# Toeplitz convolution, cross attention and two routed expert layers on residual rows

A Trainium2 kernel in raw Bass, and a series of changes to it. Each change is traced through the code, then its result is given.

Five engine programs run inside one block and are ordered only by semaphores, many of them kept per layer in `L[n]`. Each expert layer walks its weight tiles, 12 in layer 0 and 47 in layer 1. Tile t is loaded by DMA into `w_raw` slot t % 2, ScalarE copies it to `w_hi`, and GpSimd (the opening tiles) or VectorE writes the remainder to `w_lo`, so that TensorE forms each product in three passes. TensorE's gate and up results go to banks 0 to 3 and its down products accumulate in banks 4 to 7, while ScalarE and VectorE form the hidden rows between them. Routing weights are transposed into `combT`, stored to DRAM and read back as broadcast rows, and the attention between the two layers uses the same pattern of counted increments and waits.

## The inputs

The reference program's inputs, by name, type and shape:

~~~text
x: float32 [8, 128, 256]
ctx_2048: float32 [8, 128, 256]
g_xattn: float32 [2]
g_ffn: float32 [2]
L0_xattn_ssm_kernel: float32 [16, 256]
L0_xattn_D: float32 [16]
L0_ffn_w_gate: float32 [256, 8]
L0_ffn_w_gate_up: float32 [8, 256, 256]
L0_ffn_w_down: float32 [8, 128, 256]
L0_ffn_w_sh_gate_up: float32 [256, 1024]
L0_ffn_w_sh_down: float32 [512, 256]
L1_ffn_w_router: float32 [256, 32]
L1_ffn_corr_bias: float32 [32]
L1_ffn_gate_w: float32 [32, 256, 176]
L1_ffn_up_w: float32 [32, 256, 176]
L1_ffn_down_w: float32 [32, 176, 256]
L1_ffn_sh_gate_w: float32 [256, 352]
L1_ffn_sh_up_w: float32 [256, 352]
L1_ffn_sh_down_w: float32 [352, 256]
~~~

## The kernel

This version passes the check below. Parts that the changes do not touch are left out, as marked.

~~~python
from contextlib import ExitStack
import numpy as np
import concourse.bass as bass
from concourse import mybir
from concourse.alu_op_type import AluOpType as ALU
F32 = mybir.dt.float32
F32R = mybir.dt.float32r
BF16 = mybir.dt.bfloat16
U32 = mybir.dt.uint32
ACT = mybir.ActivationFunctionType
AX = mybir.AxisListType
P = 128
B, S, D = 8, 128, 256
T = B * S
KT = D // P
HALF = 512
NHALF = T // HALF
HB = HALF // S
A_HEADS, A_HD = 16, 8
C_HEADS, C_HD = 16, 16
TH = P // C_HD
HQ = 4
NQ = C_HEADS // HQ
TOEP = 4
EPS = 1e-5
RSQRT_MAGIC = 0x5F3759DF
MASK = -10000.0 * C_HD ** 0.5
LOWEST = -3.0e38
EXPERTS = [8, 32]
TOPK = [2, 6]
GROUPS, GSIZE, TOPG = 8, 4, 4
HID = [128, 176]
SHARED = [4, 3]
ROUTED = [E * M // P for E, M in zip(EXPERTS, HID)]
NT = [s + r for s, r in zip(SHARED, ROUTED)]
CHUNK = 16
GU = 2 * KT * P
WCOLS = GU + D
def build(nc, a, out):
    with ExitStack() as ctx:
        def sb(name, shape, dt=F32):
            return ctx.enter_context(nc.sbuf_tensor(name, shape, dt))
        def sem(name):
            return ctx.enter_context(nc.semaphore(name))
        X = sb("X", [P, B, D])
# ... lines 46 to 58 left out
        V = sb("V", [P, B, C_HEADS, C_HD + 1])
        KBD = sb("KBD", [P, B, KT, TH, S])
# ... lines 61 to 70 left out
        ARENA = 15 * 1024
        arena = sb("arena", [P, ARENA])
        at = [0]
        def take(*shape):
            n = int(np.prod(shape))
            v = arena[:, at[0]:at[0] + n]
            at[0] += n
            assert at[0] <= ARENA, at[0]
            if len(shape) == 1:
                return v
            names = "abcd"[:len(shape)]
            return v.rearrange(f"p ({' '.join(names)}) -> p {' '.join(names)}", **dict(zip(names, shape)))
# ... lines 83 to 115 left out
        psum = ctx.enter_context(nc.psum_tensor("psum", [P, 8, HALF], F32))
# ... lines 117 to 126 left out
        xt_ready = sem("xt_ready")
        xt_out = sem("xt_out")
        xlo_ready = sem("xlo_ready")
        kv_ready, conv_done, prod_ready, conv_out = (sem(n) for n in
            ("kv_ready", "conv_done", "prod_ready", "conv_out"))
        oT_ready = sem("oT_ready")
        x_new = sem("x_new")
        names = ("logits", "logits_kept", "router_in", "router_act", "comb_ready", "comb_T", "comb_copied",
                 "comb_out", "whi_gu", "whi_d", "first_lo", "wlo_gu", "wlo_d", "gu_done", "down_done", "silu_done",
                 "sc_done", "h_done", "hhi_done", "hlo_done", "y_bank", "y_copied", "yT_ready", "x_full")
        L = [{name: sem(f"{name}{n}") for name in names} for n in range(2)]
        w_in = [[sem(f"w_in{n}_{k}") for k in range(2)] for n in range(2)]
        c_in = [[sem(f"c_in{n}_{k}") for k in range(2)] for n in range(2)]
        (xr_ready, q_T, q_out, s_ready, mx_ready, sm_ready, exp_done, pt_ready, pt_out, pv_ready, o_out) = (
            sem(n) for n in ("xr_ready", "q_T", "q_out", "s_ready", "mx_ready", "sm_ready", "exp_done",
                             "pt_ready", "pt_out", "pv_ready", "o_out"))
        c_stats = sem("c_stats")
        comb_rest = sem("comb_rest")
        out_done = sem("out_done")
        comb_dram = [nc.dram_tensor("comb_rows0", (EXPERTS[0], T), F32, kind="Internal").ap(),
                     nc.dram_tensor("comb_rows1", (ROUTED[1] * P // CHUNK, T), F32, kind="Internal").ap()]
        lag_dram = nc.dram_tensor("lag_rows_dram", (A_HEADS, P + D), F32, kind="Internal").ap()
        def over(ap, *shape):
            return ap.unsqueeze(len(ap.shape)).broadcast_to([*ap.shape, shape[0]])
        XBANK = [[[5, 6], [7, 4]], [[2, 3], [5, 6]]]
        LOGITS = [5, 4]
        routed_pairs = [ROUTED[n] // 2 for n in range(2)]
        def turn(t, h):
            return 2 * h + t + 1 if isinstance(t, int) and t < 2 else 2 * t + (h + 1)
        def turn_before(t, h):
            return turn(t - 1, h) if isinstance(t, int) else 2 * t + (h - 1)
        block = ctx.enter_context(nc.Block())
        @block.sync
        def _(sp):
            sp.dma_start(lag_rows[:, P:], a["lags"]).then_inc(in_lags, 16)
            sp.dma_start(skip[:], a["skip"].unsqueeze(1)).then_inc(in_lags, 16)
            sp.dma_start(kT, a["ctx_T_rev"]).then_inc(in_kT, 16)
            sp.wait_ge(lags_ready, 2)
            sp.dma_start(lag_dram, lag_rows[:]).then_inc(lags_out, 16)
            sp.wait_ge(lags_out, 16)
            toeplitz = bass.AP(lag_dram.tensor, lag_dram.offset + 1, [[1, P], [P + D, A_HEADS], [1, D]])
            def load_toep(h, k):
                sp.dma_start(toep[k], toeplitz[:, bass.ds(h, 1), :].rearrange("p o l -> p (o l)")).then_inc(in_toep[k], 16)
            for k in range(TOEP):
                load_toep(k, k)
            with sp.Fori(1, A_HEADS // TOEP) as i:
                for k in range(TOEP):
                    sp.wait_ge(conv_done, TOEP * i + (k + 1 - TOEP))
                    load_toep(TOEP * i + k, k)
            sp.wait_ge(pool_kbd0, 1)
            for h in range(TH):
                rows = slice(h * C_HD, (h + 1) * C_HD)
                for t in range(KT):
                    sp.dma_start(KBD[rows, :, t, h, :], a["ctx_T"][t, rows]).then_inc(in_kbd, 16)
            def expert_loads(n):
                q, R = L[n], ROUTED[n]
                def weights(t, k):
                    if isinstance(t, int) and t < 3:
                        sp.wait_ge(q["first_lo"], min(2 * t + 2, 5))
                    if not isinstance(t, int) or t >= 2:
                        sp.wait_ge(q["wlo_d"], t - 1)
                    sp.dma_start(w_raw[:, k, :], a[f"w{n}"][t + 2]).then_inc(w_in[n][k], 16)
                def combine(r, k):
                    if n == 0:
                        src = comb_dram[0][r].unsqueeze(0).broadcast_to([P, T])
                        sp.dma_start(cb[k], src).then_inc(c_in[n][k], 16)
                    else:
                        c = P // CHUNK
                        src = comb_dram[1][bass.ds(r * c, c), :].unsqueeze(1).broadcast_to([c, CHUNK, T])
                        sp.dma_start(cb[k], src).then_inc(c_in[n][k], 16)
                for t in range(2):
                    weights(t, t)
                sp.wait_ge(q["comb_copied"], 2)
                if n == 0:
                    sp.dma_start(comb_dram[0], combT[0:EXPERTS[0], :]).then_inc(q["comb_out"], 16)
                else:
                    rep = HID[1] // CHUNK
                    def store(e0, e1, done):
                        sp.dma_start(comb_dram[1][e0 * rep:e1 * rep].rearrange("(e c) t -> e c t", c=rep),
                                     combT[e0:e1, :].unsqueeze(1).broadcast_to([e1 - e0, rep, T])).then_inc(done, 16)
                    store(0, 2, q["comb_out"])
                weights(2, 0)
                sp.wait_ge(q["comb_out"], 16)
                for k in range(2):
                    combine(k, k)
                if n == 1:
                    store(2, EXPERTS[1], comb_rest)
                    sp.wait_ge(comb_rest, 16)
                for t in range(3, SHARED[n]):
                    weights(t, t % 2)
                with sp.Fori(0, routed_pairs[n] - 1) as i:
                    for k in range(2):
                        t = 2 * i + (SHARED[n] + k)
                        weights(t, (SHARED[n] + k) % 2)
                        sp.wait_ge(q["sc_done"], 4 * i + 2 * (k + 1))
                        combine(2 * i + (k + 2), k)
            expert_loads(0)
            sp.wait_ge(L[0]["wlo_d"], NT[0] - 2)
            for k in range(2):
                sp.dma_start(w_raw[:, k, :], a["w1"][k]).then_inc(w_in[1][k], 16)
            expert_loads(1)
            for q in range(B // 2):
                sp.wait_ge(x_new, 8 + q + 1)
                sp.dma_start(out[2 * q:2 * q + 2].rearrange("b s d -> s b d"), X[:, 2 * q:2 * q + 2, :]).then_inc(out_done, 16)
            sp.wait_ge(out_done, 16 * (B // 2))
        @block.gpsimd
        def _(pool):
            def diagonal(m, n):
                pool.memset(m[:], 0.0).then_inc(pool_const, 1)
                pool.wait_ge(pool_const, n)
                pool.affine_select(out=m[:], in_=m[:], compare_op=ALU.not_equal, fill=1.0,
                                   base=0, pattern=[[-1, P]], channel_multiplier=1).then_inc(pool_const, 1)
            diagonal(ident, 1)
            kT3 = kT.rearrange("p t b s -> p (t b) s")
            def key_value(h, k, first):
                if not first:
                    pool.wait_ge(conv_done, h - 1)
                src = kT3[:, :, bass.ds(h * A_HD, A_HD)]
                pool.tensor_tensor(kv[k], src.unsqueeze(3).broadcast_to([P, KT * B, A_HD, A_HD]),
                                   src.unsqueeze(2).broadcast_to([P, KT * B, A_HD, A_HD]), ALU.mult).then_inc(kv_ready, 1)
            pool.wait_ge(in_kT, 16)
            for k in range(2):
                key_value(k, k, True)
            with pool.Fori(1, A_HEADS // 2) as i:
                for k in range(2):
                    key_value(2 * i + k, k, False)
            def first_low(n, tiles):
                q = L[n]
                for t in tiles:
                    k = t % 2
                    for cols, high in ((slice(0, GU), q["whi_gu"]), (slice(GU, WCOLS), q["whi_d"])):
                        if t == 2 and high is q["whi_d"]:
                            continue
                        pool.wait_ge(high, t + 1)
                        pool.tensor_tensor(w_lo[k][:, cols], w_raw[:, k, cols], w_hi[k][:, cols].bitcast(F32),
                                           ALU.subtract).then_inc(q["first_lo"], 1)
            diagonal(ident_bf, 3)
            pool.memset(cmask[:], 0.0).then_inc(pool_const, 1)
            pool.wait_ge(pool_const, 5)
            pool.affine_select(out=cmask[:], in_=cmask[:], compare_op=ALU.is_ge, fill=MASK,
                               base=0, pattern=[[0, HQ], [-1, S]], channel_multiplier=1).then_inc(pool_const, 1)
            pool.wait_ge(in_V, 16)
            pool.memset(V[:, :, :, C_HD:], 1.0).then_inc(pool_v1, 1)
            first_low(0, range(2))
            pool.memset(KBD[:], 0.0).then_inc(pool_kbd0, 1)
            first_low(0, [2])
            first_low(1, range(3))
        @block.scalar
        def _(act):
            for h in range(NHALF):
                act.dma_start(X[:, h * HB:(h + 1) * HB, :],
                              a["x"][h * HB:(h + 1) * HB].rearrange("b s d -> s b d")).then_inc(in_x[h], 16)
            act.dma_start(gates[:], a["gates"].unsqueeze(0).broadcast_to([P, 4])).then_inc(in_gates, 16)
            act.wait_ge(in_toep[1], 16)
            for k in range(2):
                act.dma_start(w_raw[:, k, :], a["w0"][k]).then_inc(w_in[0][k], 16)
            for n in range(2):
                act.dma_start(wr[n][:], a[f"wr{n}"]).then_inc(in_small, 16)
            act.dma_start(bias1[:], a["bias1"].unsqueeze(0).broadcast_to([P, EXPERTS[1]])).then_inc(in_small, 16)
            act.dma_start(V[:], a["ctx_v"]).then_inc(in_V, 16)
            act.wait_ge(in_gates, 16)
# ... lines 288 to 291 left out
            def first_high(n):
                for t in range(2):
                    act.wait_ge(w_in[n][t], 16)
                    act.copy(w_hi[t][:, :GU], w_raw[:, t, :GU]).then_inc(L[n]["whi_gu"], 1)
                    act.copy(w_hi[t][:, GU:], w_raw[:, t, GU:]).then_inc(L[n]["whi_d"], 1)
            def experts(n, transposed):
                q, S0, N = L[n], SHARED[n], NT[n]
                def split_gu(t, k, landed=None):
                    act.wait_ge(w_in[n][k], 16 * (t // 2 + 1) if landed is None else landed)
                    act.wait_ge(q["gu_done"], turn(0, 1) if isinstance(t, int) and t == 2 else 2 * t - 2)
                    act.copy(w_hi[k][:, :GU], w_raw[:, k, :GU]).then_inc(q["whi_gu"], 1)
                def silu(t, h):
                    act.wait_ge(q["gu_done"], turn(t, h))
                    act.activation(sg[:, h * HALF:(h + 1) * HALF], bank[2 * h], ACT.Silu).then_inc(q["silu_done"], 1)
                def high(t, k, h):
                    cols = slice(h * HALF, (h + 1) * HALF)
                    act.wait_ge(q["h_done"], turn(t, h))
                    act.copy(h_hi[k][:, cols], hh[:, cols]).then_inc(q["hhi_done"], 1)
                def step(t, k, landed=None, last=False):
                    if not last:
                        split_gu(t + 1, 1 - k, landed)
                    act.wait_ge(q["down_done"], t - 1)
                    act.copy(w_hi[k][:, GU:], w_raw[:, k, GU:]).then_inc(q["whi_d"], 1)
                    for h in range(NHALF):
                        silu(t, h)
                    for h in range(NHALF):
                        high(t, k, h)
                def x_high(h):
                    for t in range(KT):
                        act.wait_ge(xt_ready, 4 * transposed + KT * h + t + 1)
                        act.copy(xT_hi[:, t, h * HALF:(h + 1) * HALF], bank[XBANK[n][h][t]]).then_inc(xt_out, 1)
                def x_whole(h):
                    for t in range(KT):
                        act.wait_ge(xlo_ready, 4 * (transposed - 1) + KT * h + t + 1)
                        act.copy(xT[:, t, h * HALF:(h + 1) * HALF], bank[XBANK[n][h][t]]).then_inc(q["x_full"], 1)
                x_high(0)
                x_whole(0)
                silu(0, 0)
                high(0, 0, 0)
                silu(1, 0)
                x_high(1)
                x_whole(1)
                high(1, 1, 0)
                silu(0, 1)
                high(0, 0, 1)
                split_gu(2, 0)
                E = EXPERTS[n]
                if n == 0:
                    act.wait_ge(q["router_in"], 1)
                    act.activation(rt[1][:, :, 0:E], rt[0][:, :, 0:E], ACT.Exp).then_inc(q["router_act"], 1)
                else:
                    act.wait_ge(q["logits"], 1)
                    act.activation(rt[1][:, :, 0:E], bank[LOGITS[n]][:, 0:B * E].rearrange("p (b e) -> p b e", b=B),
                                   ACT.Sigmoid).then_inc(q["logits_kept"], 1)
                silu(1, 1)
                high(1, 1, 1)
                step(2, 0)
                for h in range(NHALF):
                    act.wait_ge(q["comb_T"], h + 1)
                    act.copy(combT[0:E, h * HALF:(h + 1) * HALF], bank[h][0:E, :]).then_inc(q["comb_copied"], 1)
                for t in range(3, S0):
                    step(t, t % 2)
                with act.Fori(0, routed_pairs[n] - 1) as i:
                    for k in range(2):
                        step(2 * i + (S0 + k), (S0 + k) % 2, 16 * i + 16 * ((S0 + k + 1) // 2 + 1))
                step(N - 2, N % 2)
                step(N - 1, (N - 1) % 2, last=True)
                for h in range(NHALF):
                    for t in range(KT):
                        act.wait_ge(q["y_bank"], KT * h + t + 1)
# ... lines 362 to 364 left out
            def queries(b, k):
                act.wait_ge(q_T, b + 1)
                act.copy(qc[k], bank[6][:, 0:D].rearrange("p (t s) -> p t s", t=KT)).then_inc(q_out, 1)
            def exponentials(b, k, j):
                act.wait_ge(sm_ready, NQ * b + (j + 1))
                act.activation(Pm[k][j], Sm[j % 2], ACT.Exp, scale=C_HD ** -0.5).then_inc(exp_done, 1)
            def attend(b, k, last=False, ahead=True):
                for j in range(NQ):
                    act.wait_ge(pt_ready, NQ * b + (j + 1))
                    act.copy(PTs[j % 2], bank[4 + j % 2].rearrange("p (h s) -> p h s", h=HQ)).then_inc(pt_out, 1)
                    if not last:
                        exponentials(b + 1, 1 - k, j)
                    if j == 1 and ahead:
                        queries(b + 2, k)
# ... lines 379 to 392 left out
        def _(dve):
            class Chain:
                def __init__(self):
                    self.n = 0
                def add(self, ins):
                    ins.then_inc(dve_step, 1)
                    self.n += 1
                def wait(self):
                    dve.wait_ge(dve_step, self.n)
                def link(self, ins):
                    self.add(ins)
                    self.wait()
# ... lines 405 to 407 left out
            STEPS = 13
            def statistics_step(h, m):
# ... lines 410 to 426 left out
                else:
                    chain.add(dve.scalar_tensor_tensor(out=y, in0=t, scalar=1.5, in1=y, op0=ALU.add, op1=ALU.mult))
            def statistics(h, first=0, last=STEPS):
                for m in range(first, last):
                    statistics_step(h, m)
            def batch_statistics(b):
                chain.add(dve.bn_stats(bnst[:, b, :], X[:, b, :]))
            def norm_rows(b0, b1):
                chain.wait()
                for b in range(b0, b1):
                    dve.tensor_scalar(xh[:, b, :], X[:, b, :], mv[:, b, 0:1], rstd[:, b:b + 1],
                                      ALU.subtract, ALU.mult).then_inc(norm_ready, 1)
            q3 = qT.rearrange("p t (b s) -> p (t b) s", b=B)
            def weigh(h, k, first=False):
                dve.wait_ge(conv_done, h + 1)
                if not first:
                    dve.wait_ge(conv_out, h - 1)
                y = psum[:, 4 + 2 * k:6 + 2 * k, :].rearrange("p t (b j i) -> p (t b) j i", b=B, j=A_HD)
                q = q3[:, :, bass.ds(h * A_HD, A_HD)].unsqueeze(2).broadcast_to([P, KT * B, A_HD, A_HD])
                dve.tensor_tensor(prod[k], y, q, ALU.mult).then_inc(prod_ready, 1)
            def reduce(h, k):
                dve.wait_ge(prod_ready, h + 1)
                dve.tensor_reduce(oA[:, :, bass.ds(h * A_HD, A_HD)], prod[k], AX.X, ALU.add).then_inc(conv_out, 1)
# ... lines 450 to 468 left out
            def add_pair(q, ready, gate, before):
                dve.wait_ge(ready, q + 1)
                rows = X[:, 2 * q:2 * q + 2, :].rearrange("p b d -> p (b d)")
                dve.scalar_tensor_tensor(out=rows, in0=bank[q], scalar=tgates[:, gate:gate + 1], in1=rows,
                                         op0=ALU.mult, op1=ALU.add).then_inc(x_new, 1)
                if before < 8:
                    dve.wait_ge(x_new, before + q + 1)
                    for b in (2 * q, 2 * q + 1):
                        batch_statistics(b)
# ... lines 478 to 499 left out
            def softmax_in(q, E):
                logits = bank[LOGITS[0]][:, 0:B * E].rearrange("p (b e) -> p b e", b=B)
                dve.wait_ge(q["logits"], 1)
                link(dve.tensor_reduce(rs[0], logits, AX.X, ALU.max))
                dve.tensor_tensor(rt[0][:, :, 0:E], logits, over(rs[0], E), ALU.subtract).then_inc(q["router_in"], 1)
            def route0(q):
                E, K = EXPERTS[0], TOPK[0]
# ... lines 507 to 516 left out
            def groups1(q):
                E = EXPERTS[1]
                score, sfc = rt[1], rt[2]
                dve.wait_ge(q["logits_kept"], 1)
                link(dve.tensor_tensor(sfc, score, bias1[:].unsqueeze(1).broadcast_to([P, B, E]), ALU.add))
                pair = sfc.rearrange("p b (x y) -> p (b x) y", y=2)
                hi2, lo2 = (rt[k].rearrange("p b e -> p (b e)")[:, 0:B * GROUPS * 2] for k in (4, 5))
                chain.add(dve.tensor_tensor(hi2, pair[:, :, 0], pair[:, :, 1], ALU.max))
                chain.add(dve.tensor_tensor(lo2, pair[:, :, 0], pair[:, :, 1], ALU.min))
                chain.wait()
                hi2, lo2 = (v.rearrange("p (g y) -> p g y", y=2) for v in (hi2, lo2))
                t1, t2, t3 = (rt[k].rearrange("p b e -> p (b e)")[:, B * GROUPS * 2:B * GROUPS * 3] for k in (4, 5, 6))
                gs = rt[6].rearrange("p b e -> p (b e)")[:, 0:B * GROUPS]
                chain.add(dve.tensor_tensor(t1, hi2[:, :, 0], hi2[:, :, 1], ALU.max))
                chain.add(dve.tensor_tensor(t2, hi2[:, :, 0], hi2[:, :, 1], ALU.min))
                chain.add(dve.tensor_tensor(t3, lo2[:, :, 0], lo2[:, :, 1], ALU.max))
                chain.wait()
                link(dve.tensor_tensor(t2, t2, t3, ALU.max))
                link(dve.tensor_tensor(gs, t1, t2, ALU.add))
                top_mask(gs.rearrange("p (b g) -> p b g", b=B), GROUPS, TOPG, gmask)
                fill = rt[4].rearrange("p b e -> p (b e)")[:, 0:B * GROUPS]
                gm = gmask.rearrange("p b g -> p (b g)")
                link(dve.tensor_scalar(fill, gm, 1.0, -LOWEST, ALU.subtract, ALU.mult))
                s4 = sfc.rearrange("p b (g e) -> p (b g) e", e=GSIZE)
                link(dve.tensor_tensor(s4, s4, over(gm, GSIZE), ALU.mult))
                link(dve.tensor_tensor(s4, s4, over(fill, GSIZE), ALU.add))
            def route1(q):
                score, sfc, sel = rt[1], rt[2], rt[3]
                top_mask(sfc, EXPERTS[1], TOPK[1], sel)
                dve.tensor_tensor(comb, score, sel, ALU.mult).then_inc(q["comb_ready"], 1)
            def low(n, transposed, h):
                for t in range(KT):
                    cols = slice(h * HALF, (h + 1) * HALF)
                    dve.wait_ge(xt_out, 4 * transposed + KT * h + t + 1)
                    dve.tensor_tensor(xT_lo[:, t, cols], bank[XBANK[n][h][t]], xT_hi[:, t, cols].bitcast(F32),
                                      ALU.subtract).then_inc(xlo_ready, 1)
            def hidden(n, t, h, r=None):
                q, cols = L[n], slice(h * HALF, (h + 1) * HALF)
                dve.wait_ge(q["silu_done"], turn(t, h))
                if not isinstance(t, int) or t > 0:
                    dve.wait_ge(q["hlo_done"], turn_before(t, h))
                if r is None:
                    dve.tensor_tensor(hh[:, cols], sg[:, cols], bank[2 * h + 1], ALU.mult).then_inc(q["h_done"], 1)
                else:
                    index, slot, landed = r
                    if h == 0:
                        dve.wait_ge(c_in[n][slot], landed)
                    dve.tensor_tensor(hh[:, cols], sg[:, cols], cb[slot][:, cols], ALU.mult).then_inc(q["sc_done"], 1)
                    dve.wait_ge(q["sc_done"], 2 * index + (h + 1))
                    dve.tensor_tensor(hh[:, cols], hh[:, cols], bank[2 * h + 1], ALU.mult).then_inc(q["h_done"], 1)
            def hidden_low(n, t, k, h):
                q, cols = L[n], slice(h * HALF, (h + 1) * HALF)
                dve.wait_ge(q["hhi_done"], turn(t, h))
                dve.tensor_tensor(h_lo[k][:, cols], hh[:, cols], h_hi[k][:, cols].bitcast(F32),
                                  ALU.subtract).then_inc(q["hlo_done"], 1)
            def experts(n, transposed):
                q, S0, N = L[n], SHARED[n], NT[n]
                def split_gu(t, k):
                    dve.wait_ge(q["whi_gu"], t + 1)
                    dve.tensor_tensor(w_lo[k][:, :GU], w_raw[:, k, :GU], w_hi[k][:, :GU].bitcast(F32),
                                      ALU.subtract).then_inc(q["wlo_gu"], 1)
                def step(t, k, r=None, last=False):
                    if not last:
                        split_gu(t + 1, 1 - k)
                    dve.wait_ge(q["whi_d"], t + 1)
                    dve.tensor_tensor(w_lo[k][:, GU:], w_raw[:, k, GU:], w_hi[k][:, GU:].bitcast(F32),
                                      ALU.subtract).then_inc(q["wlo_d"], 1)
                    for h in range(NHALF):
                        hidden(n, t, h, r)
                    for h in range(NHALF):
                        hidden_low(n, t, k, h)
                hidden_low(n, 0, 0, 0)
                low(n, transposed, 1)
                hidden(n, 1, 0)
                hidden_low(n, 1, 1, 0)
                hidden(n, 0, 1)
                hidden_low(n, 0, 0, 1)
                if n == 0:
                    softmax_in(q, EXPERTS[0])
                else:
                    groups1(q)
                hidden(n, 1, 1)
                hidden_low(n, 1, 1, 1)
                (route0 if n == 0 else route1)(q)
                for t in range(2, S0):
                    step(t, t % 2)
                with dve.Fori(0, routed_pairs[n] - 1) as i:
                    for k in range(2):
                        step(2 * i + (S0 + k), (S0 + k) % 2, (2 * i + k, k, 16 * i + 16))
                for k in range(2):
                    step(N - 2 + k, (N + k) % 2, (ROUTED[n] - 2 + k, k, 16 * routed_pairs[n]), last=k == 1)
            def clear_counts():
                for c in counts[:, 0, :, 0:16], counts[:, 1, :, 0:16]:
                    chain.add(dve.memset(c, 0.0))
            clear_counts()
            dve.wait_ge(act_gates, 1)
# ... lines 613 to 623 left out
            def normed(b, k):
                dve.tensor_scalar(xr[k], X[:, bass.ds(b, 1), :].rearrange("p o d -> p (o d)"), mv[:, bass.ds(b, 1), 0:1].rearrange("p o c -> p (o c)"), rstd[:, bass.ds(b, 1)],
                                  ALU.subtract, ALU.mult).then_inc(xr_ready, 1)
            def less_maximum(b, j, first=False):
                scores = bank[j].rearrange("p (h s) -> p h s", h=HQ)
                dve.wait_ge(s_ready, NQ * b + (j + 1))
                dve.tensor_reduce(mx[j % 2], scores, AX.X, ALU.max).then_inc(mx_ready, 1)
                dve.wait_ge(mx_ready, NQ * b + (j + 1))
                if not (first and j < 2):
                    dve.wait_ge(exp_done, NQ * b + (j - 1))
                dve.tensor_tensor(Sm[j % 2], scores, over(mx[j % 2], S), ALU.subtract).then_inc(sm_ready, 1)
            def add_heads(b):
                o = bank[7][:, 0:C_HEADS * (C_HD + 1)].rearrange("p (h c) -> p h c", h=C_HEADS)
                dve.wait_ge(pv_ready, b + 1)
                dve.reciprocal(rC[0], o[:, :, C_HD]).then_inc(o_out, 1)
                dve.wait_ge(o_out, 4 * b + 1)
                dve.tensor_scalar(rC[1], rC[0], tgates[:, 1:2], None, ALU.mult).then_inc(o_out, 1)
                dve.wait_ge(o_out, 4 * b + 2)
                dve.tensor_tensor(oC, o[:, :, 0:C_HD], over(rC[1], C_HD), ALU.mult).then_inc(o_out, 1)
                dve.wait_ge(o_out, 4 * b + 3)
                xb = X[:, bass.ds(b, 1), :].rearrange("p o d -> p (o d)")
                dve.tensor_tensor(xb, xb, oC.rearrange("p h c -> p (h c)"), ALU.add).then_inc(o_out, 1)
                dve.wait_ge(o_out, 4 * b + 4)
                dve.bn_stats(bnst[:, bass.ds(b, 1), :].rearrange("p o c -> p (o c)"), xb).then_inc(c_stats, 1)
# ... lines 648 to 654 left out
            for q in range(2):
                add_pair(2 + q, y0, 2, 4)
                for j in (2 * q, 2 * q + 1):
                    less_maximum(0, j, first=True)
            def attend(b, k, first=False, last=False, ahead=True, half=None, steps=()):
                if ahead:
                    dve.wait_ge(q_out, b + 1)
                    normed(b + 2, k)
                for j in range(NQ):
                    if not last:
                        less_maximum(b + 1, j)
                    if j == 0 and not first:
                        add_heads(b - 1)
                    for m in steps[j * len(steps) // NQ:(j + 1) * len(steps) // NQ]:
                        statistics_step(half, m)
            attend(0, 0, first=True, half=1, steps=range(STEPS))
            chain.wait()
            with dve.Fori(0, 2) as i:
                for k in range(2):
                    attend(2 * i + (1 + k), (1 + k) % 2)
            dve.wait_ge(c_stats, HB)
            attend(5, 1, half=0, steps=range(7))
            attend(6, 0, ahead=False, half=0, steps=range(7, STEPS))
            attend(7, 1, last=True, ahead=False)
            norm_rows(0, HB)
            clear_counts()
            low(1, 2, 0)
            add_heads(7)
            dve.wait_ge(c_stats, B)
            statistics(1, 0, 5)
            hidden(1, 0, 0)
            statistics(1, 5)
            norm_rows(HB, B)
            experts(1, 2)
            for q in range(B // 2):
                add_pair(q, L[1]["yT_ready"], 3, 8)
        @block.tensor
        def _(pe):
            def transpose_norm(n, h, banks):
                for t in range(KT):
                    for b in range(h * HB, (h + 1) * HB):
                        pe.wait_ge(norm_ready, B * n + b + 1)
                        c = (b - h * HB) * S
                        mm = pe.transpose(bank[banks[t]][:, c:c + S], xh[:, b, t * P:(t + 1) * P], ident[:])
                    mm.then_inc(xt_ready, 1)
            def convolve(h, slot, landed, first=False):
                k = slot % 2
                pe.wait_ge(kv_ready, h + 1)
                pe.wait_ge(in_toep[slot], landed)
                if not first:
                    pe.wait_ge(prod_ready, h - 1)
                near, far = toep[slot][:, 0:P], toep[slot][:, P:D]
                kv0, kv1 = (kv[k][:, t * B:(t + 1) * B].rearrange("p b j i -> p (b j i)") for t in range(KT))
                pe.matmul(bank[4 + 2 * k], near, kv0, start=True, stop=True)
                pe.matmul(bank[5 + 2 * k], far, kv0, start=True, stop=False)
                pe.matmul(bank[5 + 2 * k], near, kv1, start=False, stop=True).then_inc(conv_done, 1)
            convolve(0, 0, 16, first=True)
            pe.wait_ge(pool_const, 2)
# ... lines 713 to 727 left out
            def experts(n, norm, transposed):
                q, S0, N, E = L[n], SHARED[n], NT[n], EXPERTS[n]
                def gate_up_half(t, k, h):
                    x = slice(h * HALF, (h + 1) * HALF)
                    for g in range(2):
                        m = 0
                        for c in range(KT):
                            w = slice((g * KT + c) * P, (g * KT + c + 1) * P)
                            for wp, xp in ((w_hi[k], xT_hi), (w_hi[k], xT_lo), (w_lo[k], xT_hi)):
                                mm = pe.matmul(bank[2 * h + g], wp[:, w], xp[:, c, x], start=m == 0, stop=m == 3 * KT - 1)
                                m += 1
                    mm.then_inc(q["gu_done"], 1)
                def left(t, h):
                    pe.wait_ge(q["silu_done"], turn_before(t, h))
                    pe.wait_ge(q["h_done"], turn_before(t, h))
                def gate_up(t, k):
                    pe.wait_ge(q["wlo_gu"], t - 2)
                    for h in range(NHALF):
                        left(t, h)
                        gate_up_half(t, k, h)
                def down_half(t, k, h, first=False, last=False):
                    pe.wait_ge(q["hlo_done"], turn(t, h))
                    x = slice(h * HALF, (h + 1) * HALF)
                    for c in range(KT):
                        w = slice(GU + c * P, GU + (c + 1) * P)
                        for m, (wp, hp) in enumerate(((w_hi[k], h_hi[k]), (w_hi[k], h_lo[k]), (w_lo[k], h_hi[k]))):
                            mm = pe.matmul(bank[4 + 2 * c + h], wp[:, w], hp[:, x], start=first and m == 0,
                                           stop=last and m == 2, skip_group_check=True)
                        if last:
                            mm.then_inc(q["y_bank"], 1)
                    return mm
                def down(t, k, first=False):
                    if isinstance(t, int) and t < 2:
                        pe.wait_ge(q["first_lo"], 2 * t + 2)
                    else:
                        pe.wait_ge(q["wlo_d"], t - 1)
                    for h in range(NHALF):
                        mm = down_half(t, k, h, first)
                    mm.then_inc(q["down_done"], 1)
                def logits(h):
                    pe.wait_ge(q["x_full"], KT * (h + 1))
                    for b in range(h * HB, (h + 1) * HB):
                        for c in range(KT):
                            mm = pe.matmul(bank[LOGITS[n]][:, b * E:(b + 1) * E], xT[:, c, b * S:(b + 1) * S], wr[n][:, c, :],
                                           start=c == 0, stop=c == KT - 1)
                    return mm
                pe.wait_ge(q["first_lo"], 1)
                pe.wait_ge(xlo_ready, 4 * (transposed - 1) + KT)
                gate_up_half(0, 0, 0)
                pe.wait_ge(in_small, 48)
                logits(0)
                pe.wait_ge(q["first_lo"], 3)
                left(1, 0)
                gate_up_half(1, 1, 0)
                transpose_norm(norm, 1, XBANK[n][1])
                pe.wait_ge(xlo_ready, 4 * transposed)
                gate_up_half(0, 0, 1)
                logits(1).then_inc(q["logits"], 1)
                left(1, 1)
                gate_up_half(1, 1, 1)
                pe.wait_ge(q["router_in" if n == 0 else "logits_kept"], 1)
                down(0, 0, first=True)
                pe.wait_ge(q["first_lo"], 5)
                for h in range(NHALF):
                    left(2, h)
                    gate_up_half(2, 0, h)
                pe.wait_ge(q["comb_ready"], 1)
                pe.wait_ge(q["silu_done"], 5)
                pe.wait_ge(q["h_done"], 5)
                for h in range(NHALF):
                    for b in range(h * HB, (h + 1) * HB):
                        c = (b - h * HB) * S
                        mm = pe.transpose(bank[h][0:E, c:c + S], comb[:, b, 0:E], ident[:])
                    mm.then_inc(q["comb_T"], 1)
                down(1, 1)
                pe.wait_ge(q["comb_copied"], 2)
                for t in range(3, S0):
                    gate_up(t, t % 2)
                    down(t - 1, (t - 1) % 2)
                with pe.Fori(0, routed_pairs[n] - 1) as i:
                    for k in range(2):
                        gate_up(2 * i + (S0 + k), (S0 + k) % 2)
                        down(2 * i + (S0 + k - 1), (S0 + k - 1) % 2)
                def to_rows(h):
                    pe.wait_ge(q["y_copied"], KT * (h + 1))
                    for p in range(h * HB // 2, (h + 1) * HB // 2):
                        for b in (2 * p, 2 * p + 1):
                            for t in range(KT):
                                c = (b % 2) * D + t * P
                                mm = pe.transpose(bank[p][:, c:c + P], yT[:, t, b * S:(b + 1) * S], ident[:])
                        mm.then_inc(q["yT_ready"], 1)
# ... lines 819 to 830 left out
            def queries(b, k):
                pe.wait_ge(xr_ready, b + 1)
                if not isinstance(b, int) or b > 0:
                    pe.wait_ge(q_out, b)
                for t in range(KT):
                    mm = pe.transpose(bank[6][:, t * S:(t + 1) * S], xr[k][:, t * P:(t + 1) * P], ident[:])
                mm.then_inc(q_T, 1)
            def scores(b, k, j, first=False):
                if j == 0:
                    pe.wait_ge(q_out, b + 1)
# ... lines 841 to 846 left out
                pe.matmul(bank[j], qc[k][:, t, :], KBD[:, bass.ds(b, 1), t, h:h + HQ, :].rearrange("p o h s -> p (o h s)"),
                          start=False, stop=True).then_inc(s_ready, 1)
            def values(b, j, wait_out=True):
                pe.wait_ge(pt_out, NQ * b + (j + 1))
                if j == 0 and wait_out:
                    pe.wait_ge(o_out, 4 * b - 1)
                for h in range(HQ):
# ... lines 854 to 857 left out
                if j == NQ - 1:
                    mm.then_inc(pv_ready, 1)
            def attend(b, k, first=False, last=False, ahead=True):
                for j in range(NQ):
                    if not last:
                        scores(b + 1, 1 - k, j)
                    pe.wait_ge(exp_done, NQ * b + (j + 1))
                    if not (first and j < 2):
                        pe.wait_ge(pt_out, NQ * b + (j - 1))
                    for h in range(HQ):
                        mm = pe.transpose(bank[4 + j % 2][:, h * S:(h + 1) * S], Pm[k][j][:, h, :], ident[:])
                    mm.then_inc(pt_ready, 1)
                    if j == 1 and ahead:
                        queries(b + 2, k)
                    if j > 0:
                        values(b, j - 1, wait_out=not first)
                    elif not first:
                        values(b - 1, NQ - 1)
                    if last and j == 2:
                        transpose_norm(2, 0, XBANK[1][0])
# ... lines 878 to 892 left out
            experts(1, 2, 2)
def _pack(gate, up, down):
    n = gate.shape[1] // P
    g, u = (w.reshape(KT, P, n, P).transpose(2, 1, 0, 3).reshape(n, P, KT * P) for w in (gate, up))
    return np.concatenate([g, u, down.reshape(n, P, D)], axis=2)
def _flat(w):
    return w.transpose(1, 0, 2).reshape(D, -1)
# ... lines 900 to 924 left out
def kernel(**inputs):
# ... lines 926 to 929 left out
    for name, v in _lay_out({k: np.asarray(v) for k, v in inputs.items()}).items():
        v = np.ascontiguousarray(v)
        arrays[f"in_{name}_dram"] = v
        args[name] = nc.dram_tensor(f"in_{name}_dram", v.shape, mybir.dt.from_np(v.dtype), kind="ExternalInput").ap()
    out = nc.dram_tensor("out_0_dram", (B, S, D), F32, kind="ExternalOutput").ap()
# ... lines 935 to 938 left out
~~~

## The check

Each version is built for the chip and then run in the instruction-level simulator with its race detector on. The run must end, and the outputs must be finite and agree with the reference within bounds. A version can fail by a data race (a PSUM bank conflict among them), a semaphore race, a deadlock, NaN or inf, wrong values, a read of memory that it has not written, or a refusal by the build. The simulator fills memory that was never written with NaN and refuses most reads of bytes that still belong to an earlier tile.

## Change 1, to the kernel above

~~~diff
--- before.py
+++ after.py
@@ -201,17 +201,13 @@
                     sp.dma_start(comb_dram[0], combT[0:EXPERTS[0], :]).then_inc(q["comb_out"], 16)
                 else:
                     rep = HID[1] // CHUNK
-                    def store(e0, e1, done):
-                        sp.dma_start(comb_dram[1][e0 * rep:e1 * rep].rearrange("(e c) t -> e c t", c=rep),
-                                     combT[e0:e1, :].unsqueeze(1).broadcast_to([e1 - e0, rep, T])).then_inc(done, 16)
-                    store(0, 2, q["comb_out"])
+                    sp.dma_start(comb_dram[1].rearrange("(e c) t -> e c t", c=rep),
+                                 combT[0:EXPERTS[1], :].unsqueeze(1).broadcast_to([EXPERTS[1], rep, T])
+                                 ).then_inc(q["comb_out"], 16)
                 weights(2, 0)
                 sp.wait_ge(q["comb_out"], 16)
                 for k in range(2):
                     combine(k, k)
-                if n == 1:
-                    store(2, EXPERTS[1], comb_rest)
-                    sp.wait_ge(comb_rest, 16)
                 for t in range(3, SHARED[n]):
                     weights(t, t % 2)
                 with sp.Fori(0, routed_pairs[n] - 1) as i:
~~~

For layer 1, the change stores all of `combT` to `comb_dram[1]` in one DMA counted on `q["comb_out"]`, removing the two-part store and the `comb_rest` wait. Two things are to be checked: whether the wait for 16 on `q["comb_out"]` covers every `comb_dram[1]` row that `combine` reads, and whether the broadcast `combT` source matches the rearranged `comb_dram[1]` row for row.

`ROUTED[1]` is 32 × 176 / 128 = 44, so `comb_dram[1]` has 44 × 128 / 16 = 352 rows. In `combine`, `c` is 8, so a call reads rows 8r to 8r + 7. The first two calls read rows 0 to 15. The `sp.Fori` loop makes 21 trips, and its last call has r = 43 and reads rows 344 to 351.

The one store writes all 352 rows and is the only DMA on this layer's `q["comb_out"]`. `sp.wait_ge(q["comb_out"], 16)` stands before every `combine`, and the Trainium skill ("DMA: Bandwidth & Descriptors") states that the full 16 means all data landed. Every row that is read is covered.

`rep` is 176 // 16 = 11, and 32 × 11 = 352, so the rearranged destination is [32, 11, T], the shape of the broadcast source. Row 11e + c takes `combT[e]`. The zero step repeats the source only, and each destination row is named once. `sp.wait_ge(q["comb_copied"], 2)` puts both ScalarE copies into `combT` before the store.

Verdict: it passes the check.

Result: the version passed the check.

## Change 2, on top of change 1

~~~diff
--- before.py
+++ after.py
@@ -141,7 +141,6 @@
             sem(n) for n in ("xr_ready", "q_T", "q_out", "s_ready", "mx_ready", "sm_ready", "exp_done",
                              "pt_ready", "pt_out", "pv_ready", "o_out"))
         c_stats = sem("c_stats")
-        comb_rest = sem("comb_rest")
         out_done = sem("out_done")
         comb_dram = [nc.dram_tensor("comb_rows0", (EXPERTS[0], T), F32, kind="Internal").ap(),
                      nc.dram_tensor("comb_rows1", (ROUTED[1] * P // CHUNK, T), F32, kind="Internal").ap()]
@@ -181,9 +180,9 @@
             def expert_loads(n):
                 q, R = L[n], ROUTED[n]
                 def weights(t, k):
-                    if isinstance(t, int) and t < 3:
-                        sp.wait_ge(q["first_lo"], min(2 * t + 2, 5))
-                    if not isinstance(t, int) or t >= 2:
+                    if isinstance(t, int) and t < 2:
+                        sp.wait_ge(q["first_lo"], 2 * t + 2)
+                    else:
                         sp.wait_ge(q["wlo_d"], t - 1)
                     sp.dma_start(w_raw[:, k, :], a[f"w{n}"][t + 2]).then_inc(w_in[n][k], 16)
                 def combine(r, k):
@@ -246,27 +245,20 @@
             with pool.Fori(1, A_HEADS // 2) as i:
                 for k in range(2):
                     key_value(2 * i + k, k, False)
-            def first_low(n, tiles):
-                q = L[n]
-                for t in tiles:
-                    k = t % 2
-                    for cols, high in ((slice(0, GU), q["whi_gu"]), (slice(GU, WCOLS), q["whi_d"])):
-                        if t == 2 and high is q["whi_d"]:
-                            continue
-                        pool.wait_ge(high, t + 1)
-                        pool.tensor_tensor(w_lo[k][:, cols], w_raw[:, k, cols], w_hi[k][:, cols].bitcast(F32),
-                                           ALU.subtract).then_inc(q["first_lo"], 1)
             diagonal(ident_bf, 3)
             pool.memset(cmask[:], 0.0).then_inc(pool_const, 1)
             pool.wait_ge(pool_const, 5)
             pool.affine_select(out=cmask[:], in_=cmask[:], compare_op=ALU.is_ge, fill=MASK,
                                base=0, pattern=[[0, HQ], [-1, S]], channel_multiplier=1).then_inc(pool_const, 1)
+            pool.memset(KBD[:], 0.0).then_inc(pool_kbd0, 1)
             pool.wait_ge(in_V, 16)
             pool.memset(V[:, :, :, C_HD:], 1.0).then_inc(pool_v1, 1)
-            first_low(0, range(2))
-            pool.memset(KBD[:], 0.0).then_inc(pool_kbd0, 1)
-            first_low(0, [2])
-            first_low(1, range(3))
+            for q in L:
+                for t in range(2):
+                    for cols, high in ((slice(0, GU), q["whi_gu"]), (slice(GU, WCOLS), q["whi_d"])):
+                        pool.wait_ge(high, t + 1)
+                        pool.tensor_tensor(w_lo[t][:, cols], w_raw[:, t, cols], w_hi[t][:, cols].bitcast(F32),
+                                           ALU.subtract).then_inc(q["first_lo"], 1)
         @block.scalar
         def _(act):
             for h in range(NHALF):
@@ -330,7 +322,6 @@
                 high(1, 1, 0)
                 silu(0, 1)
                 high(0, 0, 1)
-                split_gu(2, 0)
                 E = EXPERTS[n]
                 if n == 0:
                     act.wait_ge(q["router_in"], 1)
@@ -341,6 +332,7 @@
                                    ACT.Sigmoid).then_inc(q["logits_kept"], 1)
                 silu(1, 1)
                 high(1, 1, 1)
+                split_gu(2, 0)
                 step(2, 0)
                 for h in range(NHALF):
                     act.wait_ge(q["comb_T"], h + 1)
@@ -593,6 +585,7 @@
                     groups1(q)
                 hidden(n, 1, 1)
                 hidden_low(n, 1, 1, 1)
+                split_gu(2, 0)
                 (route0 if n == 0 else route1)(q)
                 for t in range(2, S0):
                     step(t, t % 2)
@@ -671,9 +664,9 @@
             dve.wait_ge(c_stats, HB)
             attend(5, 1, half=0, steps=range(7))
             attend(6, 0, ahead=False, half=0, steps=range(7, STEPS))
-            attend(7, 1, last=True, ahead=False)
             norm_rows(0, HB)
             clear_counts()
+            attend(7, 1, last=True, ahead=False)
             low(1, 2, 0)
             add_heads(7)
             dve.wait_ge(c_stats, B)
@@ -737,7 +730,7 @@
                     pe.wait_ge(q["silu_done"], turn_before(t, h))
                     pe.wait_ge(q["h_done"], turn_before(t, h))
                 def gate_up(t, k):
-                    pe.wait_ge(q["wlo_gu"], t - 2)
+                    pe.wait_ge(q["wlo_gu"], t - 1)
                     for h in range(NHALF):
                         left(t, h)
                         gate_up_half(t, k, h)
@@ -783,10 +776,8 @@
                 gate_up_half(1, 1, 1)
                 pe.wait_ge(q["router_in" if n == 0 else "logits_kept"], 1)
                 down(0, 0, first=True)
-                pe.wait_ge(q["first_lo"], 5)
-                for h in range(NHALF):
-                    left(2, h)
-                    gate_up_half(2, 0, h)
+                gate_up(2, 0)
+                down(1, 1)
                 pe.wait_ge(q["comb_ready"], 1)
                 pe.wait_ge(q["silu_done"], 5)
                 pe.wait_ge(q["h_done"], 5)
@@ -795,7 +786,6 @@
                         c = (b - h * HB) * S
                         mm = pe.transpose(bank[h][0:E, c:c + S], comb[:, b, 0:E], ident[:])
                     mm.then_inc(q["comb_T"], 1)
-                down(1, 1)
                 pe.wait_ge(q["comb_copied"], 2)
                 for t in range(3, S0):
                     gate_up(t, t % 2)
~~~

The change moves tile 2's gate/up low split from GpSimd to VectorE's `split_gu`, renumbers its waits, and reorders several steps. Two things are to be checked: whether each wait on `first_lo`, `wlo_gu` and `wlo_d` matches its producers' new counts, and whether `xh` and `counts` are free when `norm_rows(0, HB)` and `clear_counts()` run before `attend(7, 1, last=True, ahead=False)`.

GpSimd raises `first_lo` four times per layer. The waits left are 1 and 3 before `gate_up_half`, and `2 * t + 2`, so 2 and 4, in `down` and `weights`. VectorE's `split_gu(2, 0)` raises `wlo_gu` to 1 and `step(t, ...)` splits tile t + 1, so tile t gives `t - 1`, as `gate_up` waits. `wlo_d` starts at `step(2, 0)` and also gives `t - 1`. ScalarE's `split_gu(2, 0)` follows `gu_done` 3, so tile 0's gate and up matmuls are over; it needs `h_done` 4 and nothing from `gate_up(2, 0)`, so no circle forms.

On VectorE, `attend(7, ...)` is `add_heads(6)` alone, which names neither `xh` nor `counts`. It writes row 6 of `X`; `norm_rows(0, HB)` reads rows 0 to 3, whose 13 statistics steps end in `attend(6, ...)`, and starts with `chain.wait()`. `less_maximum(7, 3)` has waited for `s_ready` 32. Matmuls complete in program order (the Trainium skill, "TensorE: Matmul & The Clock Gate"), so earlier transposes of `xh` are finished. The next, `transpose_norm(2, 0, XBANK[1][0])`, waits for `norm_ready`.

Verdict: it passes the check.

Result: the version passed the check.

## Change 3, on top of change 2

~~~diff
--- before.py
+++ after.py
@@ -730,7 +730,7 @@
                     pe.wait_ge(q["silu_done"], turn_before(t, h))
                     pe.wait_ge(q["h_done"], turn_before(t, h))
                 def gate_up(t, k):
-                    pe.wait_ge(q["wlo_gu"], t - 1)
+                    pe.wait_ge(q["wlo_gu"], t - 2)
                     for h in range(NHALF):
                         left(t, h)
                         gate_up_half(t, k, h)
~~~

The change lowers the `wlo_gu` count that `gate_up` waits for on TensorE from `t - 1` to `t - 2`. Two things are to be checked: whether `wlo_gu` at `t - 2` means that `split_gu` has written tile `t` into `w_lo[k][:, :GU]`, and whether the waits in `left` order that write before the matmuls of `gate_up_half`.

VectorE's `split_gu(2, 0)` is the first increment of `wlo_gu`, and `step(t, ...)` splits tile t + 1, so tile t is written at count `t - 1`. For t = 2 the wait is now for 0, which holds from the start. `gate_up(2, 0)` can pass it before VectorE has split tile 2, and before ScalarE's third `whi_gu`, for which that split waits.

`left(2, 0)` waits for `silu_done` 2 and `h_done` 2, and `left(2, 1)` for 4 and 4. VectorE raises `h_done` 4 in `hidden(n, 1, 1)`, ahead of `split_gu(2, 0)` in its program. ScalarE's `high(1, 1, 1)` waits for the same `h_done` 4, and its own `split_gu(2, 0)` comes next. So one count releases both `gate_up_half(2, 0, 1)` and the ScalarE copy.

That copy waits for `gu_done` 3, the end of `gate_up_half(0, 0, 1)`, and not for 5 or 6. TensorE reads `w_hi[0][:, :GU]` for tile 2 with nothing ordering ScalarE's overwrite against it, a race on `w_hi[0]` whose early reads take tile 0's weights. The same conflict on `w_lo[0]` comes later, since VectorE waits for `whi_gu` 3.

Verdict: it fails with a data race.

Result: the version failed with a data race.

~~~text
RaceCondition: Single-core race (core 0)
WRITE(w_hi0) without proper synchronization with prior op READ(w_hi0) which is PE instruction #186, but this WRITE is only synchronized with PE instructions through #160.
Prior Instruction I-2284 :  PE Matmult out=[dt.float32@psum_set+1024:[[4096, 128], [1, 512]]] in=[dt.float32r@xT_lo_set+512:[[2048, 128], [1, 512]], dt.float32r@w_hi0_set:[[768, 128], [1, 128]]] start_tensor_calc=False stop_tensor_calc=False tile_size=(128, 128) tile_position=(0, 0) 
Current Instruction I-400 : ACT TensorCopy wait:S[gu_done0]>=3 out=[dt.float32r@w_hi0_set:[[768, 128], [1, 512]]] in=[dt.float32@w_raw_set:[[1536, 128], [1, 512]]]  update:S[whi_gu0]++1
~~~
